# A change to a kernel

A Trainium2 kernel in raw Bass. Each change is traced through the code before it is run; then its result is given, and at the end why.

## The inputs

From the reference program:

~~~python
kernel_name = 'mk_recurrent_d1_jaxref_r8_5a8500'
~~~

The reference program's inputs, by name, type and shape:

~~~text
L0_attn_x: float32 [16, 512, 128]
L0_attn_time_maa_k: float32 [128]
L0_attn_time_maa_v: float32 [128]
L0_attn_time_maa_r: float32 [128]
L0_attn_time_decay: float32 [16]
L0_attn_time_faaaa: float32 [16]
L0_attn_Wr: float32 [128, 128]
L0_attn_br: float32 [128]
L0_attn_Wk: float32 [128, 128]
L0_attn_bk: float32 [128]
L0_attn_Wv: float32 [128, 128]
L0_attn_bv: float32 [128]
L0_attn_Wo: float32 [128, 128]
L0_attn_bo: float32 [128]
L0_ffn_gate_W: float32 [8, 128]
L0_ffn_w1_e: float32 [8, 128, 512]
L0_ffn_w3_e: float32 [8, 128, 512]
L0_ffn_w2_e: float32 [8, 512, 128]
L0_ffn_w1_s: float32 [8, 128, 64]
L0_ffn_w3_s: float32 [8, 128, 64]
L0_ffn_w2_s: float32 [8, 64, 128]
~~~

## The kernel

This version passes the check below. Parts that the changes do not touch are left out, as marked.

~~~python
from contextlib import ExitStack
import numpy as np
import concourse.bass as bass
from concourse import mybir
F32, F16, I32 = mybir.dt.float32, mybir.dt.float16, mybir.dt.int32
ALU = mybir.AluOpType
ACT = mybir.ActivationFunctionType
AX = mybir.AxisListType.X
P = 128
HEADS, HD = 16, 8
Q = 32
CH = P // Q
HPG = Q // HD
SEQ = 512
TPS = SEQ // P
EXPERTS, WIDTH = 8, 512
FC = WIDTH // P
EW = 3 * WIDTH
UNIT = 256
XS = SEQ + 2
SW = 2.0 ** 8
SA = 2.0 ** 8
SS = 2.0 ** 4
SY = 2.0 ** 6
CONST = {}
def constants(routed):
# ... lines 27 to 46 left out
    for name, a in parts.items():
        a = np.asarray(a, np.float32)
        CONST[name] = (at, a.shape[1])
        at += a.shape[1]
        out.append(a)
    return np.concatenate(out, 1)
def build(nc, nb, x, decay, per_head, maa, wT, bias, bias_rows, gateT, w1e, w3e, w2e, w1s, w3s, w2s, const, out):
    NTOK = nb * SEQ
    NT = NTOK // P
    SHARED = NTOK // UNIT
    ROUTED = 2 * NTOK // UNIT + EXPERTS - 1
    NU = SHARED + ROUTED
    NG = nb // 4
    NA = TPS * NG
    TPU = UNIT // P
    NTHR = NTOK // UNIT
    rows_in = nc.dram_tensor("sorted_rows", (ROUTED * UNIT, P), F32, kind="Internal").ap()
    rows_out = nc.dram_tensor("sorted_results", (ROUTED * UNIT, P), F32, kind="Internal").ap()
    ctx = ExitStack()
    with ctx:
        def sb(name, shape, dt=F32):
            return ctx.enter_context(nc.sbuf_tensor(name, shape, dt))
        def carve(*regions):
            left = [[r, 0] for r in regions]
            def take(shape, dt=F32):
                n = int(np.prod(shape[1:]))
                words = n if dt != F16 else n // 2
                for r in left:
                    if r[1] + words <= r[0].shape[1]:
                        v = r[0][:, r[1]:r[1] + words]
                        r[1] += words
                        break
                else:
                    raise ValueError("no room")
                if dt != F32:
                    v = v.bitcast(dt)
                names = "abc"[:len(shape) - 1]
                if len(names) > 1:
                    v = v.rearrange(f"p ({' '.join(names)}) -> p {' '.join(names)}", **dict(zip(names, shape[1:])))
                return v
            return take
        sems, waited = {}, {}
        def sem(name):
            if name not in sems:
                sems[name] = ctx.enter_context(nc.semaphore(name))
            return sems[name]
        def done(instruction, name, n=1):
            instruction.then_inc(sem(name), n)
        def wait(eng, name, n):
            key = (str(eng.engine), name)
            if n > waited.get(key, 0):
                waited[key] = n
                eng.wait_ge(sem(name), n)
        cst = sb("cst", [P, const.shape[1]])
        def C(name):
            at, n = CONST[name]
            return cst[:, at:at + n]
# ... lines 104 to 109 left out
        stage = sb("stage", [P, 2, EW])
        ffn = sb("ffn", [P, NT, P])
        before = sb("before", [P, P], F16)
        ones16 = sb("ones16", [P, P], F16)
# ... lines 114 to 121 left out
        psum = [ctx.enter_context(nc.psum_tensor(f"bank{i}", [P, 512], F32)) for i in range(8)]
        NXB = 3
# ... lines 124 to 132 left out
        NYB = 3
        ybuf = sb("ybuf", [P, NYB, TPU, P])
        take = carve(ffn[:, NT // 2:, :].rearrange("p a b -> p (a b)"))
        lg = take([P, NT, EXPERTS])
        ta = take([P, NT, EXPERTS])
# ... lines 138 to 142 left out
        zsum = sb("zsum", [P, NT])
        gates = [sb(f"gates{k}", [P, NT]) for k in range(2)]
        incl = take([P, EXPERTS, NT])
        posn = take([P, NT, EXPERTS])
# ... lines 147 to 198 left out
        NUM = 3
# ... lines 200 to 207 left out
        yl = take([P, 2, 512], F16)
        picked = [take([P, 2, 4, P]) for k in range(2)]
        xin = take([P, 2, 4, P])
        mo = take([P, 2, 4, P])
        gt = take([P, 2, 512])
        res = take([P, 2, 512])
# ... lines 214 to 216 left out
        block = ctx.enter_context(nc.Block())
        pe, act, dve, pool, sp = {}, {}, {}, {}, {}
        V, A, T, G = nc.vector, nc.scalar, nc.tensor, nc.gpsimd
        def rep(ap, n):
            return ap.unsqueeze(2).to_broadcast([ap.shape[0], ap.shape[1], n])
        def rep_mid(ap, n):
            return ap.unsqueeze(1).to_broadcast([ap.shape[0], n, ap.shape[1]])
        def sp_start():
            for b in range(nb):
                done(nc.sync.dma_start(rows[:, b * TPS:(b + 1) * TPS, :], x_rows[b]), f"x_in{b}", 16)
                if b == 0:
                    done(nc.sync.dma_start(cst[:, :], const), "const_in", 16)
                    done(nc.sync.dma_start(gate32[:, :], gateT), "gate_in", 16)
                    for dst, src in ((dec, decay), (hdc, per_head), (mx, maa), (w32, wT), (brk, bias)):
                        done(nc.sync.dma_start(dst[:], src), "small_in", 16)
        def expert_of(k):
            return (k - 1) % (EXPERTS + 1)
        def sp_weights(k):
            s, e = k % 2, expert_of(k)
            if k >= 2:
                wait(nc.sync, "w_lo", k - 1)
            w1, w3, w2 = (w1s, w3s, w2s) if e == EXPERTS else (w1e[e], w3e[e], w2e[e])
            for i, w in enumerate((w1, w3, w2)):
                dst = stage[:, s, i * WIDTH:(i + 1) * WIDTH]
                if e == EXPERTS and i < 2:
                    w = w.rearrange("n d f -> d n f")
                    dst = dst.rearrange("p (n f) -> p n f", n=8)
                elif i == 2:
                    w = (w.rearrange("n f d -> (n f) d") if e == EXPERTS else w).rearrange("(c p) d -> p c d", p=P)
                    dst = dst.rearrange("p (c d) -> p c d", d=P)
                done(nc.sync.dma_start(dst, w), f"w_in{s}", 16)
        def sp_zero():
            wait(nc.sync, "zeros", 1)
            n = ROUTED * UNIT
            z = zero_rows
            flat = rows_in.rearrange("(p a) d -> p (a d)", p=P)
            width, at = flat.shape[1], 0
            while at < width:
                k = min(z.shape[1], width - at)
                done(nc.sync.dma_start(flat[:, at:at + k], z[:, 0:k]), "zeroed", 16)
                at += k
        zero_rows = ffn[:, 0:NT // 2, :].rearrange("p a b -> p (a b)")
        zero_dmas = -(-ROUTED * UNIT // (NT // 2 * P))
        def dve_prologue():
            done(V.memset(ffn[:, 0:NT // 2, :], 0.0), "zeros")
            wait(V, "const_in", 16)
            done(V.tensor_copy(before[:, :], C("before")), "tri")
            done(V.memset(ones16[:, :], 1.0), "tri")
            wait(V, "gate_in", 16)
            done(V.tensor_scalar(gate32[:, :], gate32[:, :], SW, None, ALU.mult), "gate_s")
            wait(V, "gate_s", 1)
            done(V.tensor_copy(gateh[:, :], gate32[:, :]), "gate_s")
            wait(V, "gate_s", 2)
            done(V.tensor_tensor(gatel[:, :], gate32[:, :], gateh[:, :], ALU.subtract), "gate_s")
        def pool_prologue():
            for t in (xh, xl):
                for b in range(nb):
                    done(G.memset(t[:, b * XS:b * XS + 2], 0.0), "zero_cols")
        def dve_stats(b):
            wait(V, f"x_in{b}", 16)
            for t in range(b * TPS, (b + 1) * TPS):
                done(V.bn_stats(stats[:, t, :], rows[:, t, :]), "bn")
            wait(V, "bn", (b + 1) * TPS)
            for t in range(b * TPS, (b + 1) * TPS):
                done(V.bn_aggr(mv[:, t, :], stats[:, t, :]), "mv")
            wait(V, "mv", (b + 1) * TPS)
            done(V.tensor_scalar(vare[:, b * TPS:(b + 1) * TPS], mv[:, b * TPS:(b + 1) * TPS, 1], 1e-5, None,
                                 ALU.add), "vare")
        def act_std(b):
            wait(A, "vare", b + 1)
            done(A.activation(std[:, b * TPS:(b + 1) * TPS], vare[:, b * TPS:(b + 1) * TPS], ACT.Sqrt), "std")
        def dve_norm(b):
            wait(V, "std", b + 1)
            done(V.reciprocal(rstd[:, b * TPS:(b + 1) * TPS], std[:, b * TPS:(b + 1) * TPS]), "rstd")
            wait(V, "rstd", b + 1)
            for t in range(b * TPS, (b + 1) * TPS):
                done(V.tensor_scalar(rows[:, t, :], rows[:, t, :], mv[:, t, 0:1], rstd[:, t:t + 1],
                                     ALU.subtract, ALU.mult), "normed")
        def pe_flip(b):
            wait(T, "const_in", 16)
            wait(T, "normed", (b + 1) * TPS)
            if b >= 4:
                wait(T, "x_lo", b - 3)
            for t in range(TPS):
                i = T.transpose(psum[b % 4][:, t * P:(t + 1) * P], rows[:, b * TPS + t, :], C("ident"))
            done(i, "flipped")
        def act_flip(b):
            wait(A, "flipped", b + 1)
            done(A.copy(xh[:, b * XS + 2:(b + 1) * XS], psum[b % 4][:, :]), "x_hi")
        def dve_flip(b):
            wait(V, "x_hi", b + 1)
            done(V.tensor_tensor(xl[:, b * XS + 2:(b + 1) * XS], psum[b % 4][:, :], xh[:, b * XS + 2:(b + 1) * XS],
                                 ALU.subtract), "x_lo")
        def pe_gate(b):
            wait(T, "gate_s", 3)
            wait(T, "x_lo", b + 1)
            for t in range(TPS):
                at = b * XS + 2 + t * P
                o = psum[7][:, (b * TPS + t) * EXPERTS:(b * TPS + t + 1) * EXPERTS]
                T.matmul(o, xh[:, at:at + P], gateh[:, :], start=True, stop=False)
                T.matmul(o, xh[:, at:at + P], gatel[:, :], start=False, stop=False)
                i = T.matmul(o, xl[:, at:at + P], gateh[:, :], start=False, stop=True)
            done(i, "logits")
        def act_split_w(k):
            s, e = k % 2, expert_of(k)
            wait(A, "w_scaled", k + 1)
            done(A.copy(wh[:, e * EW:(e + 1) * EW], stage[:, s, :]), "w_hi")
        def pool_split_w(k):
            s, e = k % 2, expert_of(k)
            wait(G, f"w_in{s}", 48 * (k // 2 + 1))
            done(G.tensor_scalar(stage[:, s, :], stage[:, s, :], SW, None, ALU.mult), "w_scaled")
            wait(G, "w_scaled", k + 1)
            wait(G, "w_hi", k + 1)
            done(G.tensor_tensor(wl[:, e * EW:(e + 1) * EW], stage[:, s, :], wh[:, e * EW:(e + 1) * EW],
                                 ALU.subtract), "w_lo")
        def dve_route():
            n = [0]
            def link(i):
                n[0] += 1
                done(i, "route")
                wait(V, "route", n[0])
# ... lines 338 to 341 left out
            for k in range(2):
                link(V.tensor_reduce(top[k][:, :], cur[:, :, :], AX, ALU.max))
                link(V.tensor_tensor(ta[:, :, :], cur[:, :, :], rep(top[k][:, :], EXPERTS), ALU.is_equal))
                link(V.tensor_tensor(ta[:, :, :], ta[:, :, :], rank, ALU.mult))
                link(V.tensor_reduce(tc_[:, :], ta[:, :, :], AX, ALU.max))
                link(V.tensor_tensor(oh[k][:, :, :], rep(tc_[:, :], EXPERTS), rank, ALU.is_equal))
                if k == 0:
                    link(V.scalar_tensor_tensor(tb[:, :, :], oh[0][:, :, :], -3e38, lg[:, :, :], ALU.mult, ALU.add))
                    cur = tb
            link(V.tensor_tensor(chosen[:, :, :], oh[0][:, :, :], oh[1][:, :, :], ALU.add))
            done(V.tensor_tensor(ta[:, :, :], lg[:, :, :], rep(top[0][:, :], EXPERTS), ALU.subtract), "shifted")
            done(V.tensor_tensor(tc_[:, :], top[1][:, :], top[0][:, :], ALU.subtract), "shifted")
            wait(V, "counts", 1)
            for e in range(EXPERTS):
                i = V.tensor_tensor_scan(
                    incl[:, e, :], C("ones").to_broadcast([P, NT]),
                    psum[1][:, 0:NT * EXPERTS].rearrange("p (t e) -> p e t", e=EXPERTS)[:, e, :],
                    0.0, ALU.mult, ALU.add)
                done(i, "scanned")
            wait(V, "scanned", EXPERTS)
            link(V.tensor_tensor(over[:, :, :], rep(incl[:, :, NT - 1], NTHR),
                                 rep_mid(C("units")[:, 0:NTHR], EXPERTS), ALU.is_gt))
            link(V.tensor_reduce(room[:, :], over[:, :, :], AX, ALU.add))
            link(V.tensor_scalar(room[:, :], room[:, :], float(UNIT), None, ALU.mult))
            link(V.tensor_tensor_scan(ends[:, :], C("ones").to_broadcast([P, EXPERTS]), room[:, :], 0.0,
                                      ALU.mult, ALU.add))
            link(V.tensor_tensor(begins[:, :], ends[:, :], room[:, :], ALU.subtract))
            link(V.tensor_tensor(eun[:, :, 1:EXPERTS], rep(C("units")[:, 0:ROUTED], EXPERTS - 1),
                                 rep_mid(begins[:, 1:EXPERTS], ROUTED), ALU.is_ge))
            link(V.tensor_reduce(eidf[:, :], eun[:, :, 1:EXPERTS], AX, ALU.add))
            done(V.tensor_copy(eid[:, :], eidf[:, :]), "unit_experts")
            tot = psum[1][:, 0:NT * EXPERTS].rearrange("p (t e) -> p t e", e=EXPERTS)
            cum = psum[0][:, 0:NT * EXPERTS].rearrange("p (t e) -> p t e", e=EXPERTS)
            link(V.tensor_tensor(posn[:, :, :], incl[:, :, :].rearrange("p e t -> p t e"), tot, ALU.subtract))
            link(V.tensor_tensor(posn[:, :, :], posn[:, :, :], cum, ALU.add))
            link(V.tensor_tensor(posn[:, :, :], posn[:, :, :], rep_mid(begins[:, :], NT), ALU.add))
            for k in range(2):
                link(V.tensor_tensor(tb[:, :, :], posn[:, :, :], oh[k][:, :, :], ALU.mult))
                link(V.tensor_reduce(posf[:, :], tb[:, :, :], AX, ALU.add))
                done(V.tensor_copy(pos[k][:, :], posf[:, :]), "places")
                wait(V, "places", k + 1)
            wait(V, "exps", 2)
            link(V.tensor_reduce(zsum[:, :], ta[:, :, :], AX, ALU.add))
            link(V.reciprocal(zsum[:, :], zsum[:, :]))
            done(V.tensor_scalar(gates[0][:, :], zsum[:, :], 0.5, None, ALU.mult), "gates")
            wait(V, "gates", 1)
            done(V.tensor_tensor(gates[1][:, :], tc_[:, :], gates[0][:, :], ALU.mult), "gates")
        def act_route():
            wait(A, "shifted", 2)
            done(A.activation(ta[:, :, :], ta[:, :, :], ACT.Exp, scale=1.0 / SW), "exps")
            done(A.activation(tc_[:, :], tc_[:, :], ACT.Exp, scale=1.0 / SW), "exps")
        ROUTE_CHOSEN = 1 + 5 * 2 + 1 + 1
        def pe_route():
            wait(T, "tri", 2)
            wait(T, "route", ROUTE_CHOSEN)
            m = chosen[:, :, :].rearrange("p t e -> p (t e)")
            T.matmul(psum[0][:, 0:NT * EXPERTS], before[:, :], m, start=True, stop=True)
            done(T.matmul(psum[1][:, 0:NT * EXPERTS], ones16[:, :], m, start=True, stop=True), "counts")
        def pool_scatter():
            wait(G, "places", 2)
            wait(G, "normed", NT)
            wait(G, "zeroed", 16 * zero_dmas)
            for t in range(NT):
                for k in range(2):
                    done(G.indirect_dma_start(rows_in, bass.IndirectOffsetOnAxis(pos[k][:, t:t + 1], 0),
                                              rows[:, t, :], None), "scattered", 16)
        def routed(v):
            return v >= SHARED
        def sp_sorted(v):
            r = v - SHARED
            wait(nc.sync, "scattered", 16 * 2 * NT)
            if r >= NXB:
                wait(nc.sync, "s_flipped", r - NXB + 1)
            done(nc.sync.dma_start(srows[:, r % NXB, :, :],
                                   rows_in[r * UNIT:(r + 1) * UNIT, :].rearrange("(t p) d -> p t d", p=P)),
                 f"s_in{r % NXB}", 16)
        def pe_sorted(v):
            r = v - SHARED
            wait(T, f"s_in{r % NXB}", 16 * (r // NXB + 1))
            if r == 0:
                wait(T, "route", ROUTE_CHOSEN)
            if r >= 2:
                wait(T, "s_lo", r - 1)
            for t in range(TPU):
                i = T.transpose(psum[6 + r % 2][:, t * P:(t + 1) * P], srows[:, r % NXB, t, :], C("ident"))
            done(i, "s_flipped")
        def act_sorted(v):
            r = v - SHARED
            wait(A, "s_flipped", r + 1)
            if r >= NXB:
                wait(A, "up", 2 * (v - NXB + 1))
            done(A.copy(sxh[:, r % NXB, :], psum[6 + r % 2][:, 0:UNIT]), "s_hi")
        def dve_sorted(v):
            r = v - SHARED
            wait(V, "s_hi", r + 1)
            done(V.tensor_tensor(sxl[:, r % NXB, :], psum[6 + r % 2][:, 0:UNIT], sxh[:, r % NXB, :],
                                 ALU.subtract), "s_lo")
        expert_at = {}
        def weights(v, part, c):
            at = part * WIDTH + c * P
            if not routed(v):
                at += EXPERTS * EW
                return wh[:, at:at + P], wl[:, at:at + P]
            d = bass.ds(expert_at[v] + at, P)
            return wh[:, d], wl[:, d]
        def pe_up(v, h):
# ... lines 448 to 451 left out
            if routed(v):
                if h == 0:
                    wait(T, "w_lo", EXPERTS + 1)
                    wait(T, "unit_experts", 1)
                    expert_at[v] = T.value_load(eid[0:1, v - SHARED:v - SHARED + 1], min_val=0,
                                                max_val=EXPERTS - 1) * EW
                r = v - SHARED
                wait(T, "s_lo", r + 1)
                mh, ml = sxh[:, r % NXB, :], sxl[:, r % NXB, :]
            else:
                at = v * UNIT // SEQ * XS + 2 + v * UNIT % SEQ
                mh, ml = xh[:, at:at + UNIT], xl[:, at:at + UNIT]
# ... lines 464 to 473 left out
        def act_up(v, h):
            i = 2 * v + h
            wait(A, "up", i + 1)
            if i == 0:
                wait(A, "aconst_ready", 1)
            if i >= 2:
                wait(A, "gated", i - 1)
            done(A.activation(sg[:, i % 2, :], psum[2 * (i % 2)][:, :], ACT.Silu, scale=1.0 / SW), "silu")
        def dve_up(v, h):
            i = 2 * v + h
            wait(V, "silu", i + 1)
            if i >= 2:
                wait(V, "gu_lo", i - 1)
            done(V.tensor_tensor(gu[:, i % 2, :], sg[:, i % 2, :], psum[2 * (i % 2) + 1][:, :], ALU.mult), "gated")
        def act_split(v, h):
            i = 2 * v + h
            wait(A, "gated", i + 1)
            if v >= 2:
                wait(A, "down", v - 1)
            done(A.copy(guh[:, v % 2, h * 2 * UNIT:(h + 1) * 2 * UNIT], gu[:, i % 2, :]), "gu_hi")
        def dve_split(v, h):
            i = 2 * v + h
            wait(V, "gu_hi", i + 1)
            s = slice(h * 2 * UNIT, (h + 1) * 2 * UNIT)
            done(V.tensor_tensor(gul[:, v % 2, s], gu[:, i % 2, :], guh[:, v % 2, s], ALU.subtract), "gu_lo")
        def pe_down(v):
            wait(T, "gu_lo", 2 * v + 2)
            if v >= 2:
                wait(T, "y_out", v - 1)
            for c in range(FC):
                a, b = weights(v, 2, c)
                for t in range(TPU):
                    o = psum[4 + v % 2][:, t * P:(t + 1) * P]
                    s = slice(c * UNIT + t * P, c * UNIT + (t + 1) * P)
                    T.matmul(o, guh[:, v % 2, s], a, start=(c == 0 and t == 0), stop=False)
                    T.matmul(o, guh[:, v % 2, s], b, start=False, stop=False)
                    k = T.matmul(o, gul[:, v % 2, s], a, start=False,
                                 stop=(c == FC - 1 and t == TPU - 1))
            done(k, "down")
        def act_down(v):
            wait(A, "down", v + 1)
            src = psum[4 + v % 2][:, 0:UNIT]
            if not routed(v):
                if v == 0:
                    wait(A, "zeroed", 16 * zero_dmas)
                done(A.mul(ffn[:, v * TPU:(v + 1) * TPU, :].rearrange("p t d -> p (t d)"), src,
                           0.5 / 8 / SW / SW), "y_out")
            else:
                r = v - SHARED
                if r >= NYB:
                    wait(A, f"y_stored{r % NYB}", 16 * (r // NYB))
                done(A.mul(ybuf[:, r % NYB, :, :].rearrange("p t d -> p (t d)"), src, 1.0 / SW / SW), "y_out")
        def sp_down(v):
            r = v - SHARED
            if r >= 0:
                wait(nc.sync, "y_out", v + 1)
                done(nc.sync.dma_start(rows_out[r * UNIT:(r + 1) * UNIT, :].rearrange("(t p) d -> p t d", p=P),
                                       ybuf[:, r % NYB, :, :]), f"y_stored{r % NYB}", 16)
        def act_aconst():
            wait(A, "small_in", 80)
            done(A.activation(rate[:, :], dec[:, :], ACT.Exp), "rates")
            done(A.activation(rates[:, :], hdc[:, 0:HEADS], ACT.Exp), "rates")
            wait(A, "rates", 5)
            done(A.activation(wmat[:, :, :], wtmp[:, :, :], ACT.Exp, scale=-1.0), "decays")
            done(A.activation(wk[:, :].rearrange("p (h n) -> p h n", n=HD), rep(rates[:, :], HD), ACT.Exp,
                              scale=C("to_end")), "decays")
            done(A.activation(wb0[:, :], C("step"), ACT.Exp, scale=nrate[:, :]), "decays")
            done(A.activation(ws[:, :], rate[:, :], ACT.Exp, scale=-float(Q)), "decays")
        def dve_aconst():
            n = [0]
            def link(i):
                n[0] += 1
                done(i, "aconst")
                wait(V, "aconst", n[0])
# ... lines 548 to 552 left out
            link(V.tensor_scalar(nrate[:, :], rate[:, :], -1.0, None, ALU.mult))
            done(V.tensor_tensor(wtmp[:, :, :], rep(rates[:, :], Q), rep_mid(C("gap"), HEADS), ALU.mult), "rates")
            wait(V, "decays", 4)
            link(V.tensor_tensor(wmat[:, :, :], wmat[:, :, :], rep_mid(C("later"), HEADS), ALU.mult))
            link(V.tensor_tensor(wtmp[:, :, :], rep(hdc[:, HEADS:2 * HEADS], Q), rep_mid(C("same"), HEADS), ALU.mult))
            link(V.tensor_tensor(wmat[:, :, :], wmat[:, :, :], wtmp[:, :, :], ALU.add))
            link(V.tensor_scalar(wb[:, :], wb0[:, :], SY / SS / SW, None, ALU.mult))
            link(V.tensor_scalar(omx[:, :], mx[:, :], -1.0, 1.0, ALU.mult, ALU.add))
            for i in range(3):
                link(V.tensor_scalar(ws32[:, i, :], w32[:, i, :], omx[:, i:i + 1], SW, ALU.mult, ALU.mult))
# ... lines 563 to 573 left out
            link(V.scalar_tensor_tensor(brw[0:2, :], brl[0:2, :], C("ident")[0:2, 1:2], bro[0:2, :],
                                        ALU.mult, ALU.add))
            link(V.tensor_copy(f2[:, :], C("first2")))
            done(V.tensor_copy(f2y[:, :], C("first2y")), "aconst_ready")
        def dve_state0():
            wait(V, "down", NU)
            done(V.memset(st[:, :, :, :], 0.0), "ready")
        def sp_bias():
            for i in range(2):
                done(nc.sync.dma_start(bro[i:i + 1, :], bias_rows), "bias_in", 16)
        def where(u):
            return u // NG, u % NG
        def cols(t, g, shift):
            def of(tt):
                v = t[:, 4 * g * XS:4 * (g + 1) * XS].rearrange("p (b s) -> p b s", s=XS)
                return v[:, :, 2 + tt * P - shift:2 + (tt + 1) * P - shift]
            return of
        KV, PR, PK, PO = (0, 1), 2, 3, 4
        proj_order = []
        def prow(u, k):
            return proj_order.index((u, k))
        def pe_proj(u, k):
            tt, g = where(u)
            n = prow(u, k)
            o = psum[n % 2]
            if n >= 2:
                wait(T, "proj_free", n - 1)
            if u == 0 and k == 0:
                wait(T, "ready", 1)
                wait(T, "zero_cols", 2 * nb)
                wait(T, "aconst_ready", 1)
            if k not in KV:
                i = 0
                for shift in range(2):
                    mh, ml = cols(xh, g, shift)(tt), cols(xl, g, shift)(tt)
                    wsl = 3 * shift + k - PR
                    for a, m in ((wph, mh), (wph, ml), (wpl, mh)):
                        j = T.matmul(o[:, :], a[:, wsl, :], m, start=(i == 0), stop=(i == 5))
                        i += 1
            else:
                for s in range(2):
                    b = 2 * k + s
# ... lines 616 to 618 left out
                    for shift in range(2):
                        ch, cl = cols(xh, g, shift)(tt)[:, b, :], cols(xl, g, shift)(tt)[:, b, :]
                        for a, m in ((ch, wph), (ch, wpl), (cl, wph)):
                            j = T.matmul(oo, a, m[:, 3 * shift + 1:3 * shift + 3, :].rearrange("p a d -> p (a d)"),
# ... lines 623 to 625 left out
        def act_proj(u, k):
# ... lines 627 to 632 left out
            if k in KV:
# ... lines 634 to 636 left out
                done(A.copy(kth[:, s, 2 * k:2 * k + 2, :], kt[:, k, :, :]), "kt_hi")
            else:
                i = k - PR
                done(A.activation((rh, kh)[i][:, s, :], o[:, :], ACT.Identity, bias=brs[:, i:i + 1]), "proj_hi")
        def dve_proj1(u, k):
            n = prow(u, k)
            if k in KV:
                wait(V, "proj", n + 1)
                if u >= 1:
                    wait(V, "kt_lo", 2 * u + k - 1)
                v3 = psum[n % 2][:, :].rearrange("p (s c) -> p s c", s=2)
                done(V.tensor_tensor(kt[:, k, :, :], v3[:, :, 0:P], rep_mid(wk[:, :], 2), ALU.mult), "kdec")
        def dve_proj2(u, k):
# ... lines 650 to 652 left out
            if k in KV:
# ... lines 654 to 658 left out
                done(V.tensor_tensor(ktl[:, s, b, :], kt[:, k, :, :], kth[:, s, b, :], ALU.subtract),
                     "kt_lo")
            else:
                i = k - PR
                hi, lo = ((rh, rl), (kh, kl))[i]
                done(V.scalar_tensor_tensor(lo[:, s, :], o[:, :], brs[:, i:i + 1], hi[:, s, :],
                                            ALU.add, ALU.subtract), "proj_free")
        def act_mask(u, half):
            s = u % 2
            src, dst = ((rh, rmh), (rl, rml))[half]
            wait(A, "proj_free", prow(u, PR) + 1)
            for q in range(HPG):
                done(A.mul(dst[:, s, q, :], src[:, s, :], C("slot")[:, q:q + 1]), "rmask")
        def of_step(j):
            return j // 4, j % 4, j // 4 % NG
        def last_step(j):
            u, c, _ = of_step(j)
            return j - 1 if c else 4 * (u - NG) + 3
        def version(j):
            u, c, _ = of_step(j)
            return (4 * where(u)[0] + c) % 2
        def pe_inter(j):
            u, c, g = of_step(j)
            if c == 0 and u >= 1:
                wait(T, "yint", u)
            wait(T, "state_lo", j + 1)
            wait(T, "proj_free", prow(u, PR) + 1)
            for b in range(4):
                o = psum[7][:, b * P + c * Q:b * P + (c + 1) * Q]
                S = slice(b * P, (b + 1) * P)
                R = slice(b * P + c * Q, b * P + (c + 1) * Q)
# ... lines 690 to 693 left out
        def pe_update(j):
            u, c, g = of_step(j)
            wait(T, "kt_lo", 2 * u + 2)
            if j >= 1:
                wait(T, "um", j)
            R = slice(c * Q, (c + 1) * Q)
            for b in range(4):
                o = psum[6][:, b * P:(b + 1) * P]
                T.matmul(o, kth[R, u % 2, b, :], vh[R, u % 2, b, :], start=True, stop=False)
                T.matmul(o, kth[R, u % 2, b, :], vl[R, u % 2, b, :], start=False, stop=False)
                k = T.matmul(o, ktl[R, u % 2, b, :], vh[R, u % 2, b, :], start=False, stop=True)
            done(k, "upd")
        def dve_update(j):
            wait(V, "upd", j + 1)
            if j >= NUM:
                wait(V, "state", j - NUM + 1)
            done(V.tensor_tensor(um[:, j % NUM, :].rearrange("p (b d) -> p b d", b=4),
                                 psum[6][:, :].rearrange("p (b d) -> p b d", b=4),
                                 rep_mid(C("head"), 4), ALU.mult), "um")
        def dve_state(j):
            u, c, g = of_step(j)
            wait(V, "um", j + 1)
            if last_step(j) >= 0:
                wait(V, "state", last_step(j) + 1)
                wait(V, "state_lo", last_step(j) + 1)
            a = version(j)
            done(V.scalar_tensor_tensor(st[:, g, 1 - a, :], st[:, g, a, :], ws[:, 0:1], um[:, j % NUM, :],
                                        ALU.mult, ALU.add), "state")
        def act_state(j):
            u, c, g = of_step(j)
            if last_step(j) >= 0:
                wait(A, "state", last_step(j) + 1)
            else:
                wait(A, "ready", 1)
            if j >= 2:
                wait(A, "inter", j - 1)
            done(A.copy(sh[:, j % 2, :], st[:, g, version(j), :]), "state_hi")
        def pool_state(j):
            u, c, g = of_step(j)
            wait(G, "state_hi", j + 1)
            done(G.tensor_tensor(sl[:, j % 2, :], st[:, g, version(j), :], sh[:, j % 2, :], ALU.subtract),
                 "state_lo")
        def pe_local_av(u, b):
            i, s = 4 * u + b, u % 2
            n, (vu, vb) = i - 1, divmod(i - 1, 4)
            vs = vu % 2
            for g in range(CH):
                if u < NA:
                    if g == 0:
                        wait(T, "rmask", 8 * (u + 1))
                        wait(T, "proj_free", prow(u, PK) + 1)
                        if i >= 2:
                            wait(T, "a_dec", i - 1)
                    R = slice(g * Q, (g + 1) * Q)
                    wait(T, "local", 4 * i + g)
                    for n3, (ka, ra) in enumerate(((kh, rmh), (kh, rml), (kl, rmh))):
                        for c in range(CH):
                            X = slice(b * P + c * Q, b * P + (c + 1) * Q)
                            k = T.matmul(psum[2 + i % 2][c * Q:(c + 1) * Q, g * P:(g + 1) * P],
                                         ka[R, s, X], ra[R, s, :, X], start=(n3 == 0), stop=(n3 == 2))
                    done(k, "local")
                if n >= 0:
                    c = g
                    if c == 0:
                        wait(T, "a_lo", n + 1)
                        if n >= 2:
                            wait(T, "ysel", 3 * (n - 1))
                    R = slice(c * Q, (c + 1) * Q)
                    wait(T, "av", 4 * n + c)
                    for n3, (va, aa) in enumerate(((vh, ah), (vl, ah), (vh, al))):
                        for m in range(CH):
                            M, N = slice(m * Q, (m + 1) * Q), slice(m * P, (m + 1) * P)
                            k = T.matmul(psum[4 + n % 2][M, c * P:(c + 1) * P],
                                         va[R, vs, vb, M], aa[R, n % 2, N], start=(n3 == 0), stop=(n3 == 2))
                    done(k, "av")
        def dve_local1(u, b):
            i = 4 * u + b
            wait(V, "local", 4 * (i + 1))
            if i >= 2:
                wait(V, "a_lo", i - 1)
            done(V.tensor_tensor(a32[:, i % 2, :], psum[2 + i % 2][:, :],
                                 wmat[:, :, :].rearrange("p h i -> p (h i)"), ALU.mult), "a_dec")
        def act_local(u, b):
            i = 4 * u + b
            wait(A, "a_dec", i + 1)
            if i >= 2:
                wait(A, "av", 4 * (i - 1))
            done(A.copy(ah[:, i % 2, :], a32[:, i % 2, :]), "a_hi")
        def dve_local2(u, b):
            i = 4 * u + b
            wait(V, "a_hi", i + 1)
            done(V.tensor_tensor(al[:, i % 2, :], a32[:, i % 2, :], ah[:, i % 2, :], ALU.subtract), "a_lo")
        def act_av(u, b):
            i = 4 * u + b
            wait(A, "av", 4 * (i + 1))
            if u >= 2:
                wait(A, "y32", u - 1)
            y4 = psum[4 + i % 2][:, :].rearrange("p (c q i) -> p c q i", c=CH, q=HPG)
            done(A.mul(yacc[:, u % 2, b, :].rearrange("p (c i) -> p c i", c=CH), y4[:, :, 0, :],
                       C("slot_y")[:, 0:1]), "ysel0")
        def dve_av(u, b):
            i = 4 * u + b
            wait(V, "ysel0", i + 1)
            y4 = psum[4 + i % 2][:, :].rearrange("p (c q i) -> p c q i", c=CH, q=HPG)
            acc = yacc[:, u % 2, b, :].rearrange("p (c i) -> p c i", c=CH)
            for q in range(1, HPG):
                m = C("slot_y")[:, q:q + 1]
                if q > 1:
                    wait(V, "ysel", 3 * i + q - 1)
                done(V.scalar_tensor_tensor(acc, y4[:, :, q, :], m, acc, ALU.mult, ALU.add), "ysel")
        def dve_join1(u):
            s = u % 2
            wait(V, "inter", 4 * (u + 1))
            done(V.tensor_tensor(yint[:, s, :].rearrange("p (a i) -> p a i", i=Q),
                                 psum[7][:, :].rearrange("p (a i) -> p a i", i=Q),
                                 rep_mid(wb[:, :], 16), ALU.mult), "yint")
        def dve_join2(u):
            s = u % 2
            wait(V, "yint", u + 1)
            wait(V, "ysel", 12 * (u + 1))
            if u >= 2:
                wait(V, "y_lo", u - 1)
            done(V.tensor_tensor(y32[:, s, :], yint[:, s, :], yacc[:, s, :, :].rearrange("p b d -> p (b d)"),
                                 ALU.add), "y32")
        def act_join(u):
            s = u % 2
            wait(A, "y32", u + 1)
            if u >= 2:
                wait(A, "proj", prow(u - 2, PO) + 1)
            done(A.copy(yh[:, s, :], y32[:, s, :]), "y_hi")
        def dve_join3(u):
            s = u % 2
            wait(V, "y_hi", u + 1)
            done(V.tensor_tensor(yl[:, s, :], y32[:, s, :], yh[:, s, :], ALU.subtract), "y_lo")
        def pe_out(u):
            s, n = u % 2, prow(u, PO)
            wait(T, "y_lo", u + 1)
            wait(T, "proj_free", n - 1)
            for b in range(4):
                o = psum[n % 2][:, b * P:(b + 1) * P]
                D = slice(b * P, (b + 1) * P)
                T.matmul(o, f2y[:, :], brw[:, 2 * P:3 * P], start=True, stop=False)
                T.matmul(o, yh[:, s, D], wph[:, 6, :], start=False, stop=False)
                T.matmul(o, yh[:, s, D], wpl[:, 6, :], start=False, stop=False)
                k = T.matmul(o, yl[:, s, D], wph[:, 6, :], start=False, stop=True)
            done(k, "proj")
        def tile(u, b):
            tt, g = where(u)
            return (4 * g + b) * TPS + tt
        def sp_fetch(u):
            tt, g = where(u)
            wait(nc.sync, "down", NU)
            if u >= 2:
                wait(nc.sync, "res", u - 1)
            done(nc.sync.dma_start(xin[:, u % 2, :, :], x_unit[g, tt]), f"x_again{u % 2}", 16)
        def pool_fetch(u, b):
            if u == 0 and b == 0:
                wait(G, "down", NU)
                for i in range(NYB):
                    wait(G, f"y_stored{i}", 16 * len(range(i, ROUTED, NYB)))
            if u >= 2:
                wait(G, "moe", 8 * (u - 1))
            t = tile(u, b)
            for k in range(2):
                done(G.indirect_dma_start(picked[k][:, u % 2, b, :], None, rows_out,
                                          bass.IndirectOffsetOnAxis(pos[k][:, t:t + 1], 0)),
                     f"picked{u % 2}", 16)
        def dve_moe(u):
            s = u % 2
            wait(V, f"picked{s}", 16 * 8 * (u // 2 + 1))
            wait(V, "y_out", SHARED)
            wait(V, "gates", 2)
            if u >= 2:
                wait(V, "moe_silu", u - 1)
            for k in range(2):
                for b in range(4):
                    t = tile(u, b)
                    src = ffn[:, t, :] if k == 0 else mo[:, s, b, :]
                    done(V.scalar_tensor_tensor(mo[:, s, b, :], picked[k][:, s, b, :], gates[k][:, t:t + 1], src,
                                                ALU.mult, ALU.add), "moe")
                if k == 0:
                    wait(V, "moe", 8 * u + 4)
        def act_moe(u):
            s = u % 2
            wait(A, "moe", 8 * (u + 1))
            if u >= 2:
                wait(A, "res", u - 1)
            done(A.activation(gt[:, s, :], mo[:, s, :, :].rearrange("p b d -> p (b d)"), ACT.Silu), "moe_silu")
        def dve_end(u):
            s, n = u % 2, prow(u, PO)
            wait(V, "proj", n + 1)
            wait(V, "moe_silu", u + 1)
            if u >= 2:
                wait(V, f"stored{s}", 16 * (u // 2))
            done(V.scalar_tensor_tensor(res[:, s, :], psum[n % 2][:, :], 1.0 / SY / SW, gt[:, s, :],
                                        ALU.mult, ALU.mult), "proj_free")
            wait(V, "proj_free", n + 1)
            wait(V, f"x_again{s}", 16 * (u // 2 + 1))
            done(V.tensor_tensor(res[:, s, :], res[:, s, :], xin[:, s, :, :].rearrange("p b d -> p (b d)"),
                                 ALU.add), "res")
        def sp_end(u):
            tt, g = where(u)
            wait(nc.sync, "res", u + 1)
            done(nc.sync.dma_start(out_unit[g, tt], res[:, u % 2, :].rearrange("p (b d) -> p b d", b=4)),
                 f"stored{u % 2}", 16)
        stages = {
            "start": dict(sp=sp_start, dve=dve_prologue, pool=pool_prologue),
            "bias": dict(sp=sp_bias),
            "weights_in": dict(sp=sp_weights),
            "zero": dict(sp=sp_zero),
            "stats": dict(dve=dve_stats, act=act_std),
            "norm": dict(dve=dve_norm),
            "flip": dict(pe=pe_flip, act=act_flip),
            "flip2": dict(dve=dve_flip),
            "gate": dict(pe=pe_gate),
            "split_w": dict(act=act_split_w, pool=pool_split_w),
            "route": dict(dve=dve_route, act=act_route, pe=pe_route, pool=pool_scatter),
            "aconst": dict(act=act_aconst, dve=dve_aconst),
            "sorted_in": dict(sp=sp_sorted),
            "sorted": dict(pe=pe_sorted, act=act_sorted, dve=dve_sorted),
            "up": dict(pe=pe_up, act=act_up, dve=dve_up),
            "split": dict(act=act_split, dve=dve_split),
            "down": dict(pe=pe_down, act=act_down, sp=sp_down),
            "state0": dict(dve=dve_state0),
            "proj": dict(pe=pe_proj, act=act_proj, dve=dve_proj1),
            "proj2": dict(dve=dve_proj2),
            "mask": dict(act=act_mask),
            "inter": dict(pe=pe_inter),
            "update": dict(pe=pe_update, dve=dve_update),
            "state": dict(dve=dve_state),
            "state_parts": dict(act=act_state, pool=pool_state),
            "products": dict(pe=pe_local_av),
            "local": dict(dve=dve_local1, act=act_local),
            "local2": dict(dve=dve_local2),
            "av": dict(act=act_av, dve=dve_av),
            "join_state": dict(dve=dve_join1),
            "join": dict(dve=dve_join2, act=act_join),
            "join2": dict(dve=dve_join3),
            "out": dict(pe=pe_out),
            "x_again": dict(sp=sp_fetch),
            "fetch": dict(pool=pool_fetch),
            "moe": dict(dve=dve_moe, act=act_moe),
            "end": dict(dve=dve_end, sp=sp_end),
        }
        plan = [("start",), ("bias",), ("weights_in", 0), ("weights_in", 1), ("zero",)]
        split = 0
        for b in range(nb + 2):
            if b < nb:
                plan.append(("stats", b))
            if 1 <= b <= nb:
                plan += [("norm", b - 1), ("flip", b - 1)]
            if b >= 2:
                plan += [("flip2", b - 2), ("gate", b - 2)]
            if (b >= nb // 2 or b >= 6) and split <= EXPERTS:
                plan.append(("split_w", split))
                if split + 2 <= EXPERTS:
                    plan.append(("weights_in", split + 2))
                split += 1
        for k in range(split, EXPERTS + 1):
            plan.append(("split_w", k))
            if k + 2 <= EXPERTS:
                plan.append(("weights_in", k + 2))
        plan.append(("route",))
        plan.append(("aconst",))
        for v in range(NU + 1):
            if v < NU:
                if routed(v):
                    for w in range(v + 2, v + 3) if v > SHARED else range(v, v + 3):
                        if w < NU:
                            plan.append(("sorted_in", w))
                    for w in range(v + 1, v + 2) if v > SHARED else range(v, v + 2):
                        if w < NU:
                            plan.append(("sorted", w))
                for h in range(2):
                    plan += [("up", v, h), ("split", v, h)]
            if v > 0:
                plan.append(("down", v - 1))
        def proj(u, k):
            proj_order.append((u, k))
            return ("proj", u, k)
        plan += [("state0",), ("x_again", 0)]
        for k in range(4):
            plan += [proj(0, k), ("proj2", 0, k)]
            if k == PR:
                plan += [("mask", 0, 0), ("mask", 0, 1)]
        plan += [("state_parts", 0), ("update", 0), ("update", 1)]
        plan += [("fetch", 0, b) for b in range(4)]
        NJ = 4 * NA
        for u in range(NA + 1):
            for i in range(4):
                j = 4 * u + i
                more = u + 1 < NA
                if u < NA:
                    plan += [("inter", j), ("state", j)]
                    if i == 3:
                        plan.append(("join_state", u))
                    if j + 1 < NJ:
                        plan.append(("state_parts", j + 1))
                    if more:
                        plan.append(proj(u + 1, i))
                    if j + 2 < NJ:
                        plan.append(("update", j + 2))
                    if more and i == 0:
                        plan.append(("x_again", u + 1))
                    if more:
                        plan.append(("fetch", u + 1, i))
                if u < NA or i == 0:
                    plan.append(("products", u, i))
                if u < NA:
                    plan.append(("local", u, i))
                if more:
                    plan.append(("proj2", u + 1, i))
                    if i >= PR:
                        plan.append(("mask", u + 1, i - PR))
                last = (u, i - 1) if i else (u - 1, 3)
                if 0 <= last[0] < NA:
                    plan.append(("av", *last))
                if u < NA:
                    plan.append(("local2", u, i))
                if i == 0 and u > 0:
                    plan += [("join", u - 1), ("moe", u - 1)]
                if i == 1 and u > 0:
                    plan.append(("join2", u - 1))
                    proj_order.append((u - 1, PO))
                    plan += [("out", u - 1), ("end", u - 1)]
        def run(kind):
            for name, *args in plan:
                if kind in stages[name]:
                    stages[name][kind](*args)
        @block.sync
        def _(e):
            run("sp")
            for s in range(2):
                e.wait_ge(sem(f"stored{s}"), 16 * len(range(s, NA, 2)))
        @block.gpsimd
        def _(e):
            run("pool")
        @block.scalar
        def _(e):
            run("act")
        @block.vector
        def _(e):
            run("dve")
        @block.tensor
        def _(e):
            run("pe")
def kernel(**inputs):
    import concourse.bacc as bacc
    from concourse.bass_utils import run_bass_kernel_spmd
    a = {k[3:]: np.asarray(v) for k, v in inputs.items()}
    x = np.ascontiguousarray(a["attn_x"])
    nb = x.shape[0]
    arrays = {
        "x": x,
        "decay": np.repeat(a["attn_time_decay"], HD)[:, None],
        "per_head": np.broadcast_to(np.concatenate([a["attn_time_decay"], a["attn_time_faaaa"]]), (P, 2 * HEADS)),
        "maa": np.stack([a["attn_time_maa_r"], a["attn_time_maa_k"], a["attn_time_maa_v"]], 1),
        "wT": np.stack([a["attn_Wr"].T, a["attn_Wk"].T, a["attn_Wv"].T, a["attn_Wo"].T], 1),
        "bias": np.stack([a["attn_br"], a["attn_bk"]], 1),
        "bias_rows": np.concatenate([a["attn_bk"], a["attn_bv"], a["attn_bo"]])[None, :],
        "gateT": a["ffn_gate_W"].T,
        "w1e": a["ffn_w1_e"], "w3e": a["ffn_w3_e"], "w2e": a["ffn_w2_e"],
        "w1s": a["ffn_w1_s"], "w3s": a["ffn_w3_s"], "w2s": a["ffn_w2_s"],
        "const": constants(2 * nb * SEQ // UNIT + EXPERTS - 1),
    }
    arrays = {k: np.ascontiguousarray(v) for k, v in arrays.items()}
    nc = bacc.Bacc("TRN2", target_bir_lowering=False, num_devices=1)
    aps = {k: nc.dram_tensor(k, v.shape, mybir.dt.from_np(v.dtype), kind="ExternalInput").ap()
           for k, v in arrays.items()}
    out = nc.dram_tensor("out", x.shape, F32, kind="ExternalOutput").ap()
    build(nc, nb, *[aps[k] for k in arrays], out)
    return run_bass_kernel_spmd(nc, [arrays], core_ids=[0]).results[0]["out"]
~~~

## The check

Each version is built for the chip and then run in the instruction-level simulator with its race detector on. The run must end, and the outputs must be finite and agree with the reference within bounds. A version can fail by a data race, a semaphore race, a deadlock, NaN or inf, wrong values, a read of memory that it has not written, or a refusal by the build. The simulator fills memory that was never written with NaN and refuses most reads of bytes that still belong to an earlier tile.

## Change 1, to the kernel above

~~~diff
--- before.py
+++ after.py
@@ -852,30 +852,32 @@
                 for i in range(NYB):
                     wait(G, f"y_stored{i}", 16 * len(range(i, ROUTED, NYB)))
             if u >= 2:
-                wait(G, "moe", 8 * (u - 1))
+                wait(G, "moe", 4 * (u - 1))
             t = tile(u, b)
             for k in range(2):
                 done(G.indirect_dma_start(picked[k][:, u % 2, b, :], None, rows_out,
                                           bass.IndirectOffsetOnAxis(pos[k][:, t:t + 1], 0)),
                      f"picked{u % 2}", 16)
-        def dve_moe(u):
+        def pool_moe(u):
             s = u % 2
-            wait(V, f"picked{s}", 16 * 8 * (u // 2 + 1))
-            wait(V, "y_out", SHARED)
-            wait(V, "gates", 2)
-            if u >= 2:
-                wait(V, "moe_silu", u - 1)
+            tt, g = where(u)
+            wait(G, f"picked{s}", 16 * 8 * (u // 2 + 1))
+            wait(G, "y_out", SHARED)
+            wait(G, "gates", 2)
+            of = lambda a: a[:, 4 * g * TPS:4 * (g + 1) * TPS]
+            share = of(ffn).rearrange("p (b t) d -> p b t d", t=TPS)[:, :, tt, :]
             for k in range(2):
-                for b in range(4):
-                    t = tile(u, b)
-                    src = ffn[:, t, :] if k == 0 else mo[:, s, b, :]
-                    done(V.scalar_tensor_tensor(mo[:, s, b, :], picked[k][:, s, b, :], gates[k][:, t:t + 1], src,
-                                                ALU.mult, ALU.add), "moe")
-                if k == 0:
-                    wait(V, "moe", 8 * u + 4)
+                gate = of(gates[k]).rearrange("p (b t) -> p b t", t=TPS)[:, :, tt]
+                if k == 1 and u >= 2:
+                    wait(G, "moe_silu", u - 1)
+                done(G.tensor_tensor(picked[k][:, s, :, :], picked[k][:, s, :, :], rep(gate, P), ALU.mult), "moe")
+            wait(G, "moe", 4 * u + 1)
+            done(G.tensor_tensor(mo[:, s, :, :], picked[0][:, s, :, :], share, ALU.add), "moe")
+            wait(G, "moe", 4 * u + 3)
+            done(G.tensor_tensor(mo[:, s, :, :], mo[:, s, :, :], picked[1][:, s, :, :], ALU.add), "moe")
         def act_moe(u):
             s = u % 2
-            wait(A, "moe", 8 * (u + 1))
+            wait(A, "moe", 4 * (u + 1))
             if u >= 2:
                 wait(A, "res", u - 1)
             done(A.activation(gt[:, s, :], mo[:, s, :, :].rearrange("p b d -> p (b d)"), ACT.Silu), "moe_silu")
@@ -932,7 +934,7 @@
             "out": dict(pe=pe_out),
             "x_again": dict(sp=sp_fetch),
             "fetch": dict(pool=pool_fetch),
-            "moe": dict(dve=dve_moe, act=act_moe),
+            "moe": dict(pool=pool_moe, act=act_moe),
             "end": dict(dve=dve_end, sp=sp_end),
         }
         plan = [("start",), ("bias",), ("weights_in", 0), ("weights_in", 1), ("zero",)]
@@ -977,10 +979,9 @@
             if k == PR:
                 plan += [("mask", 0, 0), ("mask", 0, 1)]
         plan += [("state_parts", 0), ("update", 0), ("update", 1)]
-        plan += [("fetch", 0, b) for b in range(4)]
         NJ = 4 * NA
         for u in range(NA + 1):
-            for i in range(4):
+            for i in range(4 if u < NA else 3):
                 j = 4 * u + i
                 more = u + 1 < NA
                 if u < NA:
@@ -995,8 +996,10 @@
                         plan.append(("update", j + 2))
                     if more and i == 0:
                         plan.append(("x_again", u + 1))
-                    if more:
-                        plan.append(("fetch", u + 1, i))
+                    plan.append(("fetch", u, i))
+                if i == 2 and u > 0:
+                    proj_order.append((u - 1, PO))
+                    plan.append(("out", u - 1))
                 if u < NA or i == 0:
                     plan.append(("products", u, i))
                 if u < NA:
@@ -1005,17 +1008,17 @@
                     plan.append(("proj2", u + 1, i))
                     if i >= PR:
                         plan.append(("mask", u + 1, i - PR))
+                if i == 2 and u > 0:
+                    plan.append(("end", u - 1))
                 last = (u, i - 1) if i else (u - 1, 3)
                 if 0 <= last[0] < NA:
                     plan.append(("av", *last))
                 if u < NA:
                     plan.append(("local2", u, i))
                 if i == 0 and u > 0:
-                    plan += [("join", u - 1), ("moe", u - 1)]
+                    plan.append(("join", u - 1))
                 if i == 1 and u > 0:
-                    plan.append(("join2", u - 1))
-                    proj_order.append((u - 1, PO))
-                    plan += [("out", u - 1), ("end", u - 1)]
+                    plan += [("join2", u - 1), ("moe", u - 1)]
         def run(kind):
             for name, *args in plan:
                 if kind in stages[name]:
~~~

### Trace

1. The diff by hunk.
- `pool_fetch`: the wait before refilling `picked[k][:, u % 2]` goes from `8 * (u - 1)` to `4 * (u - 1)`.
- `dve_moe` becomes `pool_moe`: four `G.tensor_tensor` per unit over `picked`, `gates`, `ffn` and `mo`, each raising `moe` by 1.
- `act_moe`: waits for `4 * (u + 1)`.
- `stages`: "moe" runs on Pool and ACT.
- `plan`: the four early `fetch(0, b)` go; the last outer trip has three inner trips; `fetch(u, i)` runs in trip u; `out(u-1)` and its `proj_order` row move to i=2 ahead of `products`; `end(u-1)` follows `proj2`/`mask` at i=2; `moe(u-1)` moves from i=0 to the end of i=1. PSUM banks 0 and 1 and the semaphores `proj`, `proj_free`, `res`, `stored` are affected.

2. Shapes and engine rules. `of(ffn)` is [128, 16, 128]. Split by `(b t)` with t=4 and indexed at `tt`, it gives [128, 4, 128] holding tiles `(4 * g + b) * TPS + tt`, the same index as `tile(u, b)`. `of(gates[k])` gives [128, 16], then [128, 4] with step 4, and `rep(gate, P)` gives [128, 4, 128] with step 0 last. `picked[k][:, s, :, :]` and `mo[:, s, :, :]` are [128, 4, 128]. All operands are fp32 SBUF, so the Trainium skill's ban on PSUM for GpSimd is not touched. All operands start at partition 0. Arithmetic: `picked0*g0 + ffn + picked1*g1`, as before with one more rounding.

3. Count of `moe`. Unit u adds 4: mult k=0 makes 4u+1, mult k=1 makes 4u+2, first add 4u+3, second add 4u+4. The first add waits for 4u+1, covering the product in `picked[0]`; the second waits for 4u+3, covering `picked[1]` and the first sum. Could 4u+1 be met by the k=1 product instead? The skill's GPSIMD page says the eight cores do not synchronise between instructions, but each starts the next instruction only when it finishes its share of the one before and completion needs all eight, so the k=0 product completes no later than the k=1 product. Only Pool raises `moe`. The explicit waits also cover each read after write.

4. Reuse of `picked`. `fetch(2, *)` writes slot 0 and waits for `moe` ≥ 4, meaning all four instructions of unit 0. `fetch(3, *)` waits for 8, and for u=7 (if NA is 8) it waits for 24, the end of unit 5. The `waited` cache holds 4u-5 from unit u-2's last add, so the 4u-4 wait is still emitted. The matching `pool_moe(u-2)` stands at (u-1, i=1), ahead of `fetch(u, 0)`. Filling: eight indirect DMAs give 128 per unit, and `128 * (u // 2 + 1)` is the full count; the next fetch into that parity cannot be issued before unit u is finished.

5. Reuse of `mo`. Unit u writes `mo[:, s]` first in the add after the loop. ACT read that slot in `act_moe(u-2)`, which makes `moe_silu` u-1. The wait stands under `if k == 1 and u >= 2`, before the second product, hence before either add. The k=0 product needs no such wait because it does not touch `mo`. Closed by `wait(G, "moe_silu", u - 1)`.

6. Inputs that DVE used to wait for. Pool now waits for `y_out` SHARED, `gates` 2 and `picked`, so `ffn` and both gates are complete. First writes into carved `mo` and `picked` are behind `wait(G, "down", NU)` and the `y_stored` waits at fetch(0,0). Which regions `carve` covers is left out; the same Pool gate stood before the gather into `picked`, and DVE's gate for `mo` was also `down` NU through `dve_state0`. For work other than matmuls, `down` NU implies `gu_lo`, `gated`, `silu` and the first unit's `aconst_ready`. The rest of the placement is unseen.

7. Row order. Trip 0 appends rows 4 to 7 for unit 1. Trip 1 appends (2,0)=8, (2,1)=9, (2,2)=10, (0,PO)=11, (2,3)=12. PE runs proj 10, then out 11, then proj 12: the same order. DVE frees 8, 9, then `proj2(2,2)` frees 10 and `end(0)` frees 11, then `proj2(2,3)` frees 12. Is bank 1 free for row 11? `pe_out` waits for `proj_free` ≥ 10, rows 0 to 9. Row 12 in bank 0 waits for 11, so row 10 is read. `dve_end` waits for `proj` 12 and then its own `proj_free` 12. In trip NA-1 there are no projections, so PO(NA-2) follows row (NA-1,3), and PO(NA-1) follows it in trip NA. The increment inside `pe_proj` and the one in the `KV` branch of `dve_proj2` are left out; the printed `n - 1` and `n + 1` waits agree with one each per row.

8. Could the moves make a cycle? PE at (u, 2) stops in `out(u-1)` for `y_lo` u. That comes from `join2(u-1)` on DVE at i=1, after `av(u,0)` and `local2(u,1)`, which need only `products(u,1)` and earlier. ACT's `join(u-1)` is at i=0, ahead of `act_moe(u-1)`. ACT in `act_moe(u-1)` waits for `moe` 4u from Pool, whose earlier items at i=1 are `state_parts` (ACT's half earlier in the same trip) and `fetch`. `pool_moe(u-1)` waits for a `moe_silu` two units back. DVE reaches `end(u-1)` needing `proj` from PE's `out` and `moe_silu` u; both precede it in the plan. No engine waits on a later item here.

9. SP. `x_again(u+1)` at (u, 0) waits for `res` u, which is `end(u-1)` at (u, 2) on DVE. Does that end need something behind it on SP? It needs `x_again(u-1)`, issued in trip u-2, and `stored` for unit u-3, stored in trip u-2. Both are earlier on SP, so the stall resolves. `end(u+1)`, which reads the new `xin`, is two trips later.

10. Other buffers around the moved `out`/`end`. `yh` reuse: `act_join(u)` waits for `proj` at PO(u-2), at (u-1, 2), before (u+1, 0). `yl` follows through `y_hi`. `gt`: `act_moe(u)` at (u+1, 1) waits for `res` u-1, raised at (u-1, 2). `res` keeps its `stored` wait. The shortened last trip still holds `join` at 0, `join2`/`moe` at 1 and `out`/`end` at 2, so nothing is dropped, and SP's final `stored` counts stand.

11. Weighing. The riskiest new access is Pool's write of `mo` against ACT's read two units earlier, closed by the `moe_silu` wait in the k=1 trip; next is the refill of `picked`, closed by `4 * (u - 1)`. The row order and bank parity agree through all trips. What remains is the unseen carve placement and hidden projection lines. The forecast is that the version passes.

Verdict before the run: it passes the check (chance of passing: 90 in 100).

### Result

The version passed the check.

## Why change 1 passed

A near version failed with a data race:

~~~text
PsumBankConflict: PSUM bank conflict (core 0): PE WRITE(bank0) and the earlier Activation READ(bank0) both use PSUM bank 0, partitions 0-31, and nothing orders them: the earlier instruction is Activation instruction #689 and engine PE is only synchronized with Activation instructions through #688.
Prior Instruction I-3009 : ACT Activation wait:S[proj]>=11 out=[dt.float16@wwords_set:[[27648, 128], [1, 512]]] in=[dt.float32@bank0_set:[[512, 128], [1, 512]], dt.float32@brs_set:[[2, 128], [1, 1]], 1, 0] func=ActivationFunctionType.Identity  update:S[proj_hi]++1
[cut]
~~~

From that version to this one:

~~~diff
--- before.py
+++ after.py
@@ -982,5 +982,5 @@
         NJ = 4 * NA
         for u in range(NA + 1):
-            for i in range(4):
+            for i in range(4 if u < NA else 3):
                 j = 4 * u + i
                 more = u + 1 < NA
@@ -1000,5 +1000,5 @@
                 if i == 2 and u > 0:
                     proj_order.append((u - 1, PO))
-                    plan += [("out", u - 1), ("end", u - 1)]
+                    plan.append(("out", u - 1))
                 if u < NA or i == 0:
                     plan.append(("products", u, i))
@@ -1009,4 +1009,6 @@
                     if i >= PR:
                         plan.append(("mask", u + 1, i - PR))
+                if i == 2 and u > 0:
+                    plan.append(("end", u - 1))
                 last = (u, i - 1) if i else (u - 1, 3)
                 if 0 <= last[0] < NA:
~~~

It holds because `proj_free` is a count, so DVE must free rows in `proj_order`. The delicate place is the moved output row. In trip 1 the rows are (2,2)=10 in bank 0, (0,PO)=11 in bank 1 and (2,3)=12 in bank 0. PE waits for `proj_free` 11 before row 12 (`wait(T, "proj_free", n - 1)`) and reads that as rows 0 to 10 being free. `plan.append(("end", u - 1))`, placed after `proj2` and `mask`, makes DVE free 10 before 11.

The near version put `end` beside `out`, ahead of `proj2(2,2)`. The eleventh increment then came from row 11 and released PE while ACT could still be reading row 10. The message fits: the ACT instruction waits for `proj` 11, has a bias and reads bank 0, as row 10 does. The conflicting PE write is likely row 12, since the message names only its bank. There `dve_end` would also wait for `proj_free` 12 with row 10's increment behind it on DVE, a stall (not run).

The counting rule comes from the code, the unordered bank access from the message. The changed loop bound is inert: the extra last trip appended nothing. Before change 1, `end` stood at i=1 after `proj2(u + 1, 1)`, in row order.

On a chip. No chip run of this version is shown, and a pass in the simulator leaves that open.

The trace in hindsight. The forecast was right. Step 7 decided it: it recounted rows 8 to 12, placed `end(0)` after `proj2(2,2)`, and closed bank 0 with "Row 12 in bank 0 waits for 11, so row 10 is read". The near version's message shows what happens when that order is reversed. Step 2's "one more rounding" is unsupported, since both versions do two products and two sums in fp32. The recounts agree: `moe` 4 per unit, 128 increments per `picked` fill, 4u-5 cached against 4u-4 needed. Step 6 left carve placement open, and step 7 rested partly on the left-out lines of `pe_proj` and `dve_proj2`; the pass settles both doubts for the simulator only. Step 11 ranked the `mo` write as riskiest and the refill of `picked` next, and only noted that the row order agrees, though the near version broke on the row order.

To carry over. When a change moves a stage that raises a shared counting semaphore, check that the engine raising it still does so in the numbering order that the waiters assume, and that the count releasing each PSUM bank covers that bank's previous row.
